# A change to a kernel

A Trainium2 kernel in Tile for eight cores. Each change is traced through the code before it is run; then its result is given, and at the end why.

## The inputs

From the reference program:

~~~python
kernel_name = 'mk_sandwich_d1_jaxref_r4_2e5e98'
~~~

The reference program's inputs, by name, type and shape, before any split over the cores:

~~~text
L0_attn_hidden: bfloat16 [8, 512, 256]
L0_attn_norm1_w: bfloat16 [256]
L0_attn_norm2_w: bfloat16 [256]
L0_attn_g_wq: bfloat16 [256, 256]
L0_attn_g_kv_down: bfloat16 [256, 64]
L0_attn_g_k_up: bfloat16 [64, 64]
L0_attn_g_v_up: bfloat16 [64, 64]
L0_attn_g_wo: bfloat16 [256, 256]
L0_attn_l_wq: bfloat16 [256, 256]
L0_attn_l_wk: bfloat16 [256, 64]
L0_attn_l_wv: bfloat16 [256, 64]
L0_attn_l_wo: bfloat16 [256, 256]
L0_ffn_gate_w: bfloat16 [256, 8]
L0_ffn_w1: bfloat16 [8, 256, 1024]
L0_ffn_w2: bfloat16 [8, 1024, 256]
L0_ffn_w3: bfloat16 [8, 256, 1024]
~~~

## The kernel

This version passes the check below.

~~~python
from contextlib import ExitStack
import numpy as np
import ml_dtypes
from concourse import mybir
import concourse.bass as bass
F = mybir.dt.float32
R = mybir.dt.float32r
B = mybir.dt.bfloat16
ALU = mybir.AluOpType
ACT = mybir.ActivationFunctionType
AX = mybir.AxisListType
CORES = ("core_a", "core_b", "hbm")
def input_shard_spec():
    return {"L0_attn_hidden": (CORES, None, None)}
def _consts():
    r = np.arange(128)
    f = np.zeros((128, 512), np.float32)
    f[:, 0:128] = np.eye(128)
    f[r, 128 + 128 + r // 32] = 1.0 / 32.0
    f[:, 384:512] = (r[:, None] // 32 == r[None] // 32) & (r[:, None] % 16 == r[None] % 16)
    sel = np.zeros((32, 640), np.float32)
    for t in range(5):
        for g in range(4):
            sel[4 * t + g, 128 * t + 32 * g : 128 * t + 32 * g + 32] = 1.0
    tabs = np.zeros((128, 1024), np.float32)
    for li, base in enumerate((1e6, 1e4)):
        inv = (1.0 / np.float32(base) ** (np.arange(0, 16, 2, dtype=np.float32) / np.float32(16))).astype(np.float32)
        fr = np.arange(512, dtype=np.float32)[None, :] * inv[:, None]
        c, s = np.cos(fr.astype(np.float64)), np.sin(fr.astype(np.float64))
        tab = np.zeros((32, 512))
        for d in range(16):
            tab[d] = c[d // 2]
            tab[16 + d] = -s[d // 2] if d % 2 == 0 else s[d // 2]
        tabs[:, 512 * li : 512 * li + 512] = np.tile(tab, (4, 1))
    k = np.arange(128)[:, None]
    q = np.arange(192)[None, :]
    m = np.zeros((128, 992), np.float32)
    m[:, 448:576] = q[:, :128] > k
    m[:, 576:704] = 1.0
    m[:, 704:832] = np.eye(128)
    m[:, 832:992] = np.arange(160)[None]
    m[:, 320:448] = ((q >= k) & (q - k < 64))[:, :128]
    m[:, 0:128] = (q[:, :128] >= k)
    m[:, 128:320] = (q >= k) & (q - k < 64)
    return f, sel, tabs, m.astype(ml_dtypes.bfloat16)
def kernel(tc, ins, outs):
    nc = tc.nc
    cf, cs_, ctb, cm = _consts()
    cf_d = nc.inline_tensor(cf, name="cst_f")
    csel_d = nc.inline_tensor(cs_, name="cst_s")
    ctab_d = nc.inline_tensor(ctb, name="cst_t")
    cm_d = nc.inline_tensor(cm, name="cst_m")
    I = {k[3:]: v for k, v in ins.items()}
    G, V, S, T = nc.gpsimd, nc.vector, nc.scalar, nc.tensor
    with ExitStack() as es:
        P = es.enter_context(tc.sbuf_pool(name="sb", bufs=1))
        x = P.tile([128, 4, 256], B, name="x")
        mk = P.tile([128, 992], B, name="mk")
        w1 = P.tile([128, 8, 2, 1024], B, name="w1")
        w3 = P.tile([128, 8, 2, 1024], B, name="w3")
        w2 = P.tile([128, 8, 8, 256], B, name="w2")
        gw_b = P.tile([128, 2, 8], B, name="gw_b")
        bias = P.tile([128, 4], F, name="bias")
        tmp4 = P.tile([128, 4], F, name="tmp4")
        tmp4b = P.tile([128, 4], F, name="tmp4b")
        h = P.tile([128, 4, 256], F, name="h")
        xn = P.tile([128, 4, 256], F, name="xn")
        xsb = P.tile([128, 4, 256], B, name="xsb")
        posm = P.tile([128, 4, 8], F, name="posm")
        gmb = P.tile([128, 4, 8], B, name="gmb")
        yo = P.tile([128, 4, 256], B, name="yo")
        fl = P.tile([128, 8], F, name="fl")
        good = P.tile([128, 8], F, name="good")
        flag = P.tile([1, 1], mybir.dt.int32, name="flag")
        V.memset(bias[:, 0:1], 1e-5)
        V.memset(bias[:, 1:2], 1e-6)
        V.memset(bias[:, 2:3], -4.0)
        V.memset(bias[:, 3:4], 1e-11)
        V.memset(fl[:], 0.0)
        def attention(safe):
            with ExitStack() as ph:
                attention_body(safe, ph)
        def attention_body(safe, ph):
            sfx = "r" if safe else ""
            Q = ph.enter_context(tc.sbuf_pool(name="at" + sfx, bufs=1))
            Q2 = ph.enter_context(tc.sbuf_pool(name="at2" + sfx, bufs=2))
            PS = ph.enter_context(tc.psum_pool(name="ps" + sfx, bufs=1))
            big = lambda: PS.tile([128, 2, 512], F, name="big", tag="big", bufs=2)
            acc = lambda: PS.tile([128, 512], F, name="acc", tag="acc", bufs=2)
            ndt = lambda: PS.tile([128, 512], F, name="nd", tag="nd", bufs=2)
            S.preload_act_table_set("natural_log_exp_and_others")
            xv = I["attn_hidden"][0].rearrange("(t p) d -> p t d", p=128)
            if not safe:
                nc.sync.dma_start(out=x[:, 0:2], in_=xv[:, 0:2])
                S.dma_start(out=x[:, 2:4], in_=xv[:, 2:4])
            wq_b = Q.tile([128, 2, 2, 256], B, name="wq_b")
            nc.sync.dma_start(out=wq_b[:, 0], in_=I["attn_g_wq"][:, :].rearrange("(k p) n -> p k n", p=128))
            cs = Q.tile([128, 512], R, name="cs")
            G.dma_start(out=cs[:], in_=cf_d[:, :])
            kvd_b = Q.tile([128, 2, 64], B, name="kvd_b")
            nc.sync.dma_start(out=kvd_b[:], in_=I["attn_g_kv_down"][:, :].rearrange("(k p) n -> p k n", p=128))
            nw = Q.tile([128, 2, 2], B, name="nw")
            nc.sync.dma_start(out=nw[:, 0, :], in_=I["attn_norm1_w"][:].rearrange("(k p) -> p k", p=128))
            up_b = Q.tile([64, 2, 64], B, name="up_b")
            nc.sync.dma_start(out=up_b[:, 0, :], in_=I["attn_g_k_up"][:, :])
            nc.sync.dma_start(out=up_b[:, 1, :], in_=I["attn_g_v_up"][:, :])
            tabs = Q.tile([128, 2, 512], F, name="tabs")
            S.dma_start(out=tabs[:, 0], in_=ctab_d[:, 0:512])
            sel = Q.tile([32, 5, 128], R, name="sel")
            G.dma_start(out=sel[:], in_=csel_d[:, :].rearrange("p (t c) -> p t c", t=5))
            if not safe:
                S.dma_start(out=mk[:], in_=cm_d[:, :])
            S.dma_start(out=tabs[:, 1], in_=ctab_d[:, 512:1024])
            wo_b = Q.tile([128, 2, 2, 256], B, name="wo_b")
            for li, nm in enumerate(("attn_g_wo", "attn_l_wo")):
                for g in range(4):
                    nc.sync.dma_start(out=wo_b[32 * g : 32 * g + 32, li], in_=I[nm][64 * g : 64 * g + 64, :].rearrange("(pr r) n -> r pr n", r=32))
            nc.sync.dma_start(out=nw[:, 1, :], in_=I["attn_norm2_w"][:].rearrange("(k p) -> p k", p=128))
            nc.sync.dma_start(out=wq_b[:, 1], in_=I["attn_l_wq"][:, :].rearrange("(k p) n -> p k n", p=128))
            lkv_b = Q.tile([128, 2, 2, 64], B, name="lkv_b")
            nc.sync.dma_start(out=lkv_b[:, 0], in_=I["attn_l_wk"][:, :].rearrange("(k p) n -> p k n", p=128))
            nc.sync.dma_start(out=lkv_b[:, 1], in_=I["attn_l_wv"][:, :].rearrange("(k p) n -> p k n", p=128))
            if not safe:
                nc.sync.dma_start(out=gw_b[:], in_=I["ffn_gate_w"][:, :].rearrange("(k p) e -> p k e", p=128))
                for e in range(8):
                    nc.sync.dma_start(out=w1[:, e], in_=I["ffn_w1"][e].rearrange("(k p) f -> p k f", p=128))
                    nc.sync.dma_start(out=w3[:, e], in_=I["ffn_w3"][e].rearrange("(k p) f -> p k f", p=128))
                    nc.sync.dma_start(out=w2[:, e], in_=I["ffn_w2"][e].rearrange("(k p) d -> p k d", p=128))
            ident = cs[:, 0:128].bitcast(F)
            zsum = cs[:, 128:384]
            psm = cs[:, 384:512]
            nwf = Q.tile([128, 2, 2], F, name="nwf")
            wqc = Q.tile([128, 2, 4, 2, 128], R, name="wqc")
            kvd = Q.tile([128, 2, 128], R, name="kvd")
            kupc = Q.tile([64, 128], R, name="kupc")
            vup = Q.tile([64, 64], R, name="vup")
            wkc = Q.tile([128, 2, 128], R, name="wkc")
            wv = Q.tile([128, 2, 64], R, name="wv")
            wo = Q.tile([128, 2, 2, 256], R, name="wo")
            zz = Q.tile([128, 2, 64], F, name="zz")
            vp = Q.tile([128, 2, 4, 4, 48], B, name="vp")
            onp = Q.tile([128, 48], B, name="onp")
            G.memset(zz[:], 0.0)
            G.memset(vp[:], 0.0)
            G.memset(onp[:], 0.0)
            G.memset(onp[:, 16:32], 1.0)
            G.tensor_copy(kvd[:, :, 64:128], zz[:])
            def rotcols(dst, src):
                d = dst.rearrange("p a n (h c) -> p a n h c", h=2)
                G.tensor_copy(d[:, :, :, 0], src)
                dr = d[:, :, :, 1].rearrange("p a n (i two) -> p a n i two", two=2)
                sr = src.rearrange("p a n (i two) -> p a n i two", two=2)
                for w in range(2):
                    G.tensor_copy(dr[:, :, :, :, w], sr[:, :, :, :, 1 - w])
            def wq_build(li):
                rotcols(
                    wqc[:, li].rearrange("p t k (g c) -> p t (k g) c", g=4),
                    wq_b[:, li].rearrange("p k (g t d) -> p t (k g) d", g=4, t=4),
                )
            def v4(ap):
                return ap.rearrange("p (a g c) -> p a g c", a=1, g=4)
            epsI = Q.tile([128, 128], R, name="epsI")
            G.tensor_scalar(epsI[:], cs[:, 0:128].bitcast(F), 1e-6, None, ALU.mult)
            wq_build(0)
            G.tensor_copy(kvd[:, :, 0:64], kvd_b[:])
            G.tensor_copy(nwf[:, 0], nw[:, 0])
            rotcols(v4(kupc[:]), v4(up_b[:, 0]))
            G.tensor_copy(vup[:], up_b[:, 1])
            G.tensor_copy(wo[:, 0], wo_b[:, 0])
            def ln_stats(src, nm):
                mv = Q.tile([128, 4, 2], F, name=nm + "_mv")
                for t in range(4):
                    st = Q2.tile([128, V.BN_STATS_DIM], F, name="bnst")
                    V.bn_stats(out=st[:], in_=src[:, t, :])
                    V.bn_aggr(out=mv[:, t, :], in_=st[:])
                return mv
            mv = ln_stats(x, "ln0")
            eb = Q.tile([128, 4], F, name="eb")
            ebr = Q.tile([128, 4, 128], R, name="ebr")
            rv = Q.tile([128, 4], F, name="rv")
            rstd = Q.tile([128, 4], F, name="rstd0")
            for t in range(4):
                V.tensor_scalar(xn[:, t], x[:, t], mv[:, t, 0:1], None, ALU.subtract)
            G.tensor_scalar(eb[:], mv[:, :, 1], 1.0 + 1e-6, 1e-11, ALU.mult, ALU.add)
            G.tensor_copy(ebr[:], eb[:].unsqueeze(2).to_broadcast([128, 4, 128]))
            rsq(rv[:], mv[:, :, 1], bias[:, 3:4], tmp4b[:], 1.0 + 1e-6)
            rsq(rstd[:], mv[:, :, 1], bias[:, 0:1], tmp4[:])
            for t in range(4):
                G.tensor_scalar(h[:, t], xn[:, t], rstd[:, t : t + 1], None, ALU.mult)
            onerow = am = None
            if safe:
                onerow = Q.tile([128, 128], R, name="onerow")
                am = Q.tile([128, 3, 128], F, name="am")
                G.memset(am[:], 0.0)
                for g in range(4):
                    G.memset(am[32 * g : 32 * g + 1, 1], 1.0)
                G.tensor_copy(onerow[:], am[:, 1])
                G.affine_select(out=am[:, 2], in_=am[:, 0], pattern=[[1, 128]], compare_op=ALU.is_ge, fill=-1e30, base=-65, channel_multiplier=-1)
                G.affine_select(out=am[:, 0], in_=am[:, 0], pattern=[[-1, 128]], compare_op=ALU.is_ge, fill=-1e30, base=0, channel_multiplier=1)
                G.affine_select(out=am[:, 1], in_=am[:, 0], pattern=[[1, 128]], compare_op=ALU.is_ge, fill=-1e30, base=63, channel_multiplier=-1)
            def row_maxima(li, qcr, t):
                cols = Q.tile([128, 4, 128], F, name="mxc", tag="mxc")
                V.memset(cols[:], 0.0)
                for i in range(4):
                    for g in range(4):
                        r = slice(32 * g, 32 * g + 32)
                        k0 = 0 if li == 0 else max(0, 128 * i - 128)
                        n = 128 * i + 128 - k0
                        ps = acc()
                        T.matmul(ps[:, 0:n], qcr[r, t, 128 * i : 128 * i + 128], qcr[r, 4, k0 : k0 + n], start=True, stop=True)
                        sm = Q2.tile([128, 512], F, name="sm", tag="sm", bufs=1)
                        if n > 128 and li == 0:
                            V.tensor_copy(sm[:, 0 : n - 128], ps[:, 0 : n - 128])
                        elif n > 128:
                            V.tensor_add(sm[:, 0:128], ps[:, 0:128], am[:, 2])
                        V.tensor_add(sm[:, n - 128 : n], ps[:, n - 128 : n], am[:, li])
                        V.tensor_reduce(out=cols[:, i, 32 * g : 32 * g + 1], in_=sm[:, 0:n], axis=AX.X, op=ALU.max)
                pt = acc()
                for i in range(4):
                    T.transpose(pt[:, 128 * i : 128 * i + 128], cols[:, i], ident)
                negmax = Q.tile([128, 512], R, name="negmax", tag="negmax")
                V.tensor_scalar(negmax[:], pt[:], -1.0, None, ALU.mult)
                return negmax
            EXP = dict(func=ACT.Exp, bias=0.0 if safe else bias[:, 2:3], scale=0.25)
            def layer(li, src, h, after_xt=None):
                xt = Q.tile([128, 2, 512], R, name="xt", tag="xt")
                for kt in range(2):
                    ps = acc()
                    for t in range(4):
                        T.transpose(ps[:, 128 * t : 128 * t + 128], src[:, t, 128 * kt : 128 * kt + 128], ident)
                    if kt == 0:
                        S.activation(out=xt[:, kt], in_=ps[:], func=ACT.Copy, scale=nwf[:, li, kt : kt + 1])
                    else:
                        V.tensor_scalar(xt[:, kt], ps[:], nwf[:, li, kt : kt + 1], None, ALU.mult)
                if after_xt:
                    after_xt()
                tab = tabs[:, li]
                qcr = Q.tile([128, 5, 512], R, name="qc", tag="qc")
                qc = qcr[:].bitcast(F)
                kb = acc()
                misc = big()
                q23 = big()
                qb = [ndt()[:], ndt()[:], q23[:, 0], q23[:, 1]]
                def qproj(t):
                    for kt in range(2):
                        T.matmul(qb[t], wqc[:, li, t, kt], xt[:, kt], start=kt == 0, stop=kt == 1)
                def square(t):
                    sq = Q2.tile([128, 512], R, name="sq", tag="sq", bufs=3)
                    S.activation(out=sq[:], in_=kb[:] if t == 4 else qb[t], func=ACT.Square)
                    return sq
                def meansq(dst, t, sq, first, last):
                    if first:
                        for u in range(4):
                            T.matmul(dst[:, 128 * u : 128 * u + 128], ebr[:, u], epsI[:], start=u == 0, stop=False, skip_group_check=True)
                    off = 128 - 4 * t
                    T.matmul(dst, zsum[:, off : off + 128], sq[:], start=False, stop=last, skip_group_check=True)
                def rsqrt_rows(ss, nm):
                    rt = Q.tile([32, 512], F, name="rt" + nm)
                    rs = Q.tile([32, 512], R, name="rs" + nm)
                    S.activation(out=rt[:], in_=ss[0:32], func=ACT.Ln, bias=bias[0:32, 1:2])
                    S.activation(out=rs[:], in_=rt[:], func=ACT.Exp, scale=-0.5)
                    return rs
                def bcast(t, rs):
                    bc = acc()
                    T.matmul(bc[:], sel[0:20, t], rs[0:20], start=True, stop=True)
                    return bc
                def rope(t):
                    V.tensor_mul(qcr[:, t], qb[t], tab)
                psl = latT = None
                if li == 0:
                    psl = acc()
                    for kt in range(2):
                        T.matmul(psl[:], kvd[:, kt], xt[:, kt], start=kt == 0, stop=kt == 1)
                    latT = Q.tile([64, 512], R, name="latT")
                    S.activation(out=latT[:], in_=psl[0:64], func=ACT.Copy)
                    qproj(0)
                    T.matmul(kb[:], kupc[:], latT[:], start=True, stop=True)
                else:
                    for kt in range(2):
                        T.matmul(kb[:], wkc[:, kt], xt[:, kt], start=kt == 0, stop=kt == 1)
                    qproj(0)
                qproj(1)
                kc = Q2.tile([128, 512], R, name="kc", bufs=1)
                sq0 = [(0, square(0))]
                V.tensor_mul(kc[:], kb[:], tab)
                sq0.append((4, square(4)))
                rope(0)
                sq0.append((1, square(1)))
                kr = acc()
                T.matmul(kr[:], psm, kc[:], start=True, stop=True)
                qproj(2)
                ssa = misc[:, 0]
                for n, (t, sq) in enumerate(sq0):
                    meansq(ssa, t, sq, n == 0, n == 2)
                rsa = rsqrt_rows(ssa, "a")
                V.tensor_copy(qcr[:, 4], kr[:])
                qproj(3)
                sq2 = [(2, square(2)), (3, square(3))]
                psv = misc[:, 1]
                for t in range(4):
                    if li == 0:
                        T.matmul(psv[:, 64 * t : 64 * t + 64], latT[:, 128 * t : 128 * t + 128], vup[:], start=True, stop=True)
                    else:
                        for kt in range(2):
                            T.matmul(psv[:, 64 * t : 64 * t + 64], xt[:, kt, 128 * t : 128 * t + 128], wv[:, kt], start=kt == 0, stop=kt == 1)
                V.tensor_tensor(vp[:, li, :, :, 16:32], psv[:, 0:256].rearrange("p (t g d) -> p t g d", t=4, g=4), rv[:].unsqueeze(2).unsqueeze(3).to_broadcast([128, 4, 4, 16]), ALU.mult)
                for t in (4, 0):
                    bc = bcast(t, rsa)
                    V.tensor_mul(qcr[:, t], qc[:, t], bc[:])
                rope(1)
                rope(2)
                rope(3)
                ssb = None
                rsb = None
                if safe:
                    ssb = acc()
                    for m_, (t_, sq) in enumerate(sq2):
                        meansq(ssb[:], t_, sq, m_ == 0, m_ == 1)
                    rsb = rsqrt_rows(ssb, "b")
                    for t in (1, 2, 3):
                        bc = bcast(t, rsa if t == 1 else rsb)
                        V.tensor_mul(qcr[:, t], qc[:, t], bc[:])
                at = Q.tile([128, 2, 512], R, name="at", tag="at")
                wid = (512, 384, 256, 128) if li == 0 else (192, 192, 192, 128)
                segs = ((0,), (1,), (2, 3)) if li == 0 else ((0, 1), (2, 3))
                NS = len(segs)
                nd = {}
                negmax = {}
                def score(t, si, blk, pt):
                    js = segs[si]
                    if safe and si == 0 and blk == 0:
                        negmax[t] = row_maxima(li, qcr, t)
                    sc = big()
                    o = 0
                    for j in js:
                        for b in range(2):
                            r = slice(64 * blk + 32 * b, 64 * blk + 32 * b + 32)
                            T.matmul(sc[:, b, o : o + wid[j]], qcr[r, 4, 128 * j : 128 * j + 128], qcr[r, t, 128 * j : 128 * j + wid[j]], start=True, stop=not safe)
                            if safe:
                                T.matmul(sc[:, b, o : o + wid[j]], onerow[r, :], negmax[t][r, 128 * j : 128 * j + wid[j]], start=False, stop=True)
                        o += wid[j]
                    S.activation(out=pt[:, 2 * blk : 2 * blk + 2, 0:o], in_=sc[:, :, 0:o], **EXP)
                def mask(si, pt):
                    js = segs[si]
                    if li == 0 and len(js) == 1:
                        pm, m = pt[:, :, 0:128], mk[:, 0:128].unsqueeze(1).to_broadcast([128, 4, 128])
                    elif li == 0:
                        pm = pt[:].rearrange("p g (u c) -> p g u c", u=2)[:, :, :, 0:128]
                        m = mk[:, 0:128].unsqueeze(1).unsqueeze(1).to_broadcast([128, 4, 2, 128])
                    elif si == 0:
                        pm = pt[:].rearrange("p g (u c) -> p g u c", u=2)
                        m = mk[:, 128:320].unsqueeze(1).unsqueeze(1).to_broadcast([128, 4, 2, 192])
                    else:
                        pm, m = pt[:, :, 0:320], mk[:, 128:448].unsqueeze(1).to_broadcast([128, 4, 320])
                    V.tensor_mul(pm, pm, m)
                def pv(t, si, pt, i):
                    pr, tt = t // 2, t % 2
                    if (tt, si, i) == (0, 0, 0):
                        nd[pr] = (ndt(), ndt())
                    lo = 16 if tt == 0 else 0
                    o = 0
                    for j in segs[si]:
                        q0, w = 128 * j, wid[j]
                        for g in range(4):
                            lhs = vp[:, li, j, g, lo : lo + 32] if i == 1 else onp[:, lo : lo + 32]
                            T.matmul(nd[pr][i][32 * g : 32 * g + 32, q0 : q0 + w], lhs, pt[:, g, o : o + w], start=(tt, j) == (0, 0), stop=(tt, j) == (1, 3), skip_group_check=True)
                        o += w
                lds = [Q2.tile([128, 512], F, name="ld", tag="ld", bufs=2) for _ in range(2)]
                def guard(pr):
                    if not safe:
                        V.tensor_reduce(out=fl[:, 2 * li + pr : 2 * li + pr + 1], in_=lds[pr][:], axis=AX.X, op=ALU.max, apply_absolute_value=True)
                def finish(pr, c0, c1):
                    den, num = nd[pr]
                    ld = lds[pr]
                    rec = Q2.tile([128, 512], F, name="rec", bufs=1)
                    S.activation(out=ld[:, c0:c1], in_=den[:, c0:c1], func=ACT.Ln)
                    S.activation(out=rec[:, c0:c1], in_=ld[:, c0:c1], func=ACT.Exp, scale=-1.0)
                    V.tensor_mul(at[:, pr, c0:c1], num[:, c0:c1], rec[:, c0:c1])
                LAG = 0 if safe else 2
                steps = [(t, si) for t in range(4) for si in range(NS)]
                pts = {}
                for n in range(len(steps) + LAG):
                    old = steps[n - LAG] if n >= LAG else None
                    if n < len(steps):
                        t, si = steps[n]
                        pt = pts[n] = Q2.tile([128, 4, 512 if li == 0 else 384], B, name="pt", tag="pt", bufs=2 if safe else 4)
                        score(t, si, 0, pt)
                    if old:
                        pv(*old, pts[n - LAG], 0)
                    if n == 0 and not safe:
                        ssb = acc()
                        for m_, (t_, sq) in enumerate(sq2):
                            meansq(ssb[:], t_, sq, m_ == 0, m_ == 1)
                    if n < len(steps):
                        score(t, si, 1, pt)
                        mask(si, pt)
                    if n == 0 and not safe:
                        bc = bcast(1, rsa)
                        V.tensor_mul(qcr[:, 1], qc[:, 1], bc[:])
                    if old:
                        pv(*old, pts[n - LAG], 1)
                        if old == (1, NS - 1):
                            finish(0, 0, 512)
                            guard(0)
                    if n == 0 and not safe:
                        rsb = rsqrt_rows(ssb, "b")
                    if n < len(steps) and t in (1, 2) and si == 0 and not safe:
                        bc = bcast(t + 1, rsb)
                        V.tensor_mul(qcr[:, t + 1], qc[:, t + 1], bc[:])
                pos = []
                for half in range(2):
                    finish(1, 256 * half, 256 * half + 256)
                    po = acc()
                    pos.append(po)
                    for t2 in range(2):
                        t = 2 * half + t2
                        for pr in range(2):
                            T.matmul(po[:, 256 * t2 : 256 * t2 + 256], at[:, pr, 128 * t : 128 * t + 128], wo[:, li, pr], start=pr == 0, stop=pr == 1)
                for half in range(2):
                    V.tensor_add(h[:, 2 * half : 2 * half + 2], h[:, 2 * half : 2 * half + 2], pos[half][:].rearrange("p (t d) -> p t d", t=2))
                return guard
            ENG = {mybir.EngineType.PE, mybir.EngineType.Activation, mybir.EngineType.DVE}
            with tc.manual_schedule(engines=ENG):
                guard0 = layer(0, xn, h)
                wq_build(1)
                for kt in range(2):
                    rotcols(v4(wkc[:, kt]), v4(lkv_b[:, 0, kt]))
                G.tensor_copy(wv[:], lkv_b[:, 1])
                G.tensor_copy(nwf[:, 1], nw[:, 1])
                G.tensor_copy(wo[:, 1], wo_b[:, 1])
                ss1 = Q.tile([128, 4], F, name="ss1")
                sqj = Q.tile([128, 256], F, name="sqj")
                eb1 = Q.tile([128, 4], F, name="eb1")
                def stats():
                    guard0(1)
                    for t in range(4):
                        S.activation(out=sqj[:], in_=h[:, t], func=ACT.Square, accum_out=ss1[:, t : t + 1])
                    G.tensor_scalar(eb1[:], ss1[:], 1.0 / 256.0, 1e-6, ALU.mult, ALU.add)
                    G.tensor_copy(ebr[:], eb1[:].unsqueeze(2).to_broadcast([128, 4, 128]))
                    rsq(rv[:], ss1[:], bias[:, 1:2], tmp4[:], 1.0 / 256.0)
                layer(1, h, h, stats)(1)
            def ln_apply(out, src, mv, rs_):
                for t in range(4):
                    V.tensor_scalar(out[:, t], src[:, t], mv[:, t, 0:1], rs_[:, t : t + 1], ALU.subtract, ALU.mult)
            mv1 = ln_stats(h, "ln1")
            rs1 = Q.tile([128, 4], F, name="rs1")
            rsq(rs1[:], mv1[:, :, 1], bias[:, 0:1], tmp4[:])
            ln_apply(h, h, mv1, rs1)
            V.tensor_add(h[:], h[:], x[:])
            mv2 = ln_stats(h, "ln2")
            rs2 = Q.tile([128, 4], F, name="rs2")
            rsq(rs2[:], mv2[:, :, 1], bias[:, 0:1], tmp4[:])
            ln_apply(xn, h, mv2, rs2)
            S.activation(out=xsb[:], in_=xn[:], func=ACT.Copy)
            gw = Q.tile([128, 2, 8], F, name="gw")
            G.tensor_copy(gw[:], gw_b[:])
            xsT = Q.tile([128, 2, 512], F, name="xsT", tag="xt")
            for kt in range(2):
                ps = acc()
                for t in range(4):
                    nc.tensor.transpose(ps[:, 128 * t : 128 * t + 128], xn[:, t, 128 * kt : 128 * kt + 128], ident)
                if kt == 0:
                    S.activation(out=xsT[:, kt], in_=ps[:], func=ACT.Copy)
                else:
                    V.tensor_copy(xsT[:, kt], ps[:])
            pl = acc()
            for t in range(4):
                for kt in range(2):
                    nc.tensor.matmul(pl[:, 8 * t : 8 * t + 8], xsT[:, kt, 128 * t : 128 * t + 128], gw[:, kt], start=kt == 0, stop=kt == 1)
            lg = Q.tile([128, 4, 8], F, name="lg")
            V.tensor_copy(lg[:], pl[:, 0:32].rearrange("p (t e) -> p t e", t=4))
            mx = Q.tile([128, 4, 8], F, name="mx")
            mi = Q.tile([128, 4, 8], mybir.dt.uint32, name="mi")
            for t in range(4):
                V.max(out=mx[:, t], in_=lg[:, t])
                V.max_index(out=mi[:, t], in_max=mx[:, t], in_values=lg[:, t])
            mif = Q.tile([128, 4, 2], F, name="mif")
            V.tensor_copy(mif[:], mi[:, :, 0:2])
            iota8 = mk[:, 832:840].unsqueeze(1).to_broadcast([128, 4, 8])
            oh1 = Q.tile([128, 4, 8], F, name="oh1")
            oh2 = Q.tile([128, 4, 8], F, name="oh2")
            V.tensor_tensor(oh1[:], iota8, mif[:, :, 0:1].to_broadcast([128, 4, 8]), ALU.is_equal)
            V.tensor_tensor(oh2[:], iota8, mif[:, :, 1:2].to_broadcast([128, 4, 8]), ALU.is_equal)
            selb = Q.tile([128, 4, 8], B, name="selb")
            V.tensor_add(selb[:], oh1[:], oh2[:])
            pp = acc()
            for t in range(4):
                for u in range(t + 1):
                    nc.tensor.matmul(pp[:, 8 * t : 8 * t + 8], mk[:, 448:576] if u == t else mk[:, 576:704], selb[:, u], start=u == 0, stop=u == t)
            dl = Q.tile([128, 4, 1], F, name="dl")
            V.tensor_sub(dl[:], mx[:, :, 1:2], mx[:, :, 0:1])
            S.activation(out=dl[:], in_=dl[:], func=ACT.Exp)
            g1 = Q.tile([128, 4, 1], F, name="g1")
            V.tensor_scalar(g1[:], dl[:], 1.0, None, ALU.add)
            V.reciprocal(g1[:], g1[:])
            V.tensor_mul(dl[:], dl[:], g1[:])
            V.tensor_mul(oh1[:], oh1[:], g1[:].to_broadcast([128, 4, 8]))
            V.tensor_mul(oh2[:], oh2[:], dl[:].to_broadcast([128, 4, 8]))
            V.tensor_add(gmb[:], oh1[:], oh2[:])
            V.scalar_tensor_tensor(posm[:], pp[:, 0:32].rearrange("p (t e) -> p t e", t=4), 1.0, selb[:], ALU.add, ALU.mult)
            V.tensor_scalar(posm[:], posm[:], -1.0, None, ALU.add)
            if not safe:
                V.tensor_reduce(out=fl[:, 4:5], in_=posm[:], axis=AX.XY, op=ALU.max)
        def rsq(out, in_, beps, tmp, scale=1.0):
            S.activation(out=tmp, in_=in_, func=ACT.Ln, bias=beps, scale=scale)
            S.activation(out=out, in_=tmp, func=ACT.Exp, scale=-0.5)
        def raise_flag(W2, PA):
            V.tensor_scalar(good[:, 0:4], fl[:, 0:4], 60.0, None, ALU.is_le)
            V.tensor_scalar(good[:, 4:5], fl[:, 4:5], 159.5, None, ALU.is_le)
            one = W2.tile([128, 1], F, name="one", bufs=1)
            V.memset(one[:], 1.0)
            ps = PA.tile([128, 257], F, name="yp", tag="m", bufs=2)
            T.matmul(ps[0:1, 0:5], one[:], good[:, 0:5], start=True, stop=True)
            fs = W2.tile([1, 1], F, name="fs", bufs=1)
            V.tensor_reduce(out=fs[:], in_=ps[0:1, 0:5], axis=AX.X, op=ALU.add)
            V.tensor_copy(flag[:], fs[:])
        def experts(safe):
            with ExitStack() as xs:
                experts_body(safe, xs)
        def experts_body(safe, xs):
            sfx = "r" if safe else ""
            W2 = xs.enter_context(tc.sbuf_pool(name="wk" + sfx, bufs=2, reuse_waits="tile"))
            PA = xs.enter_context(tc.psum_pool(name="pa" + sfx, bufs=1))
            oacc = [PA.tile([128, 2, 256], F, name="oacc%d" % i) for i in range(2)]
            CAP = 160
            ib = mk[:, 704:832]
            hts, ohs = [], []
            def combine(c, first, last):
                ct, yb = c
                for t in range(4):
                    nc.tensor.matmul(oacc[t // 2][:, t % 2], ct[:, 128 * t : 128 * t + 128], yb[:], start=first and t % 2 == 0, stop=last, skip_group_check=True)
            def window():
                for e in range(8):
                    oh = W2.tile([128, 4, CAP], B, name="oh", tag="oh", bufs=8)
                    for t in range(4):
                        V.tensor_scalar(oh[:, t], mk[:, 832:992], posm[:, t, e : e + 1], None, ALU.is_equal)
                    ohs.append(oh)
                    xg = PA.tile([128, 2, CAP], F, name="xg", tag="m", bufs=2)
                    for kt in range(2):
                        for t in range(4):
                            nc.tensor.matmul(xg[:, kt], xsb[:, t, 128 * kt : 128 * kt + 128], oh[:, t], start=t == 0, stop=t == 3)
                    xgb = W2.tile([128, 2, CAP], B, name="xgb")
                    S.activation(out=xgb[:], in_=xg[:], func=ACT.Copy)
                    hT = W2.tile([128, 8, CAP], B, name="hT", tag="hT", bufs=8)
                    hts.append(hT)
                    for f0 in (0, 3, 6):
                        nf = min(3, 8 - f0)
                        pa = PA.tile([128, 3, CAP], F, name="pa", tag="pa", bufs=2)
                        pb = PA.tile([128, 3, CAP], F, name="pb", tag="pb", bufs=2)
                        for dst, w in ((pa, w1), (pb, w3)):
                            for f in range(nf):
                                for kt in range(2):
                                    c0 = 128 * (f0 + f)
                                    nc.tensor.matmul(dst[:, f], w[:, e, kt, c0 : c0 + 128], xgb[:, kt], start=kt == 0, stop=kt == 1)
                        sa = W2.tile([128, 3, CAP], B, name="sa")
                        S.activation(out=sa[:, 0:nf], in_=pa[:, 0:nf], func=ACT.Silu)
                        V.tensor_mul(hT[:, f0 : f0 + nf], sa[:, 0:nf], pb[:, 0:nf])
                    ctp = PA.tile([128, 512], B, name="ctp", tag="m", bufs=2)
                    for t in range(4):
                        nc.tensor.transpose(ctp[:, 128 * t : 128 * t + 128], oh[:, t, 0:128], ib)
                    ct = W2.tile([128, 512], B, name="ct")
                    V.tensor_copy(ct[:], ctp[:])
                    yp = PA.tile([128, 257], F, name="yp", tag="m", bufs=2)
                    for t in range(4):
                        nc.tensor.matmul(yp[:, 256:257], oh[:, t, 0:128], gmb[:, t, e : e + 1], start=t == 0, stop=t == 3)
                    for f in range(8):
                        nc.tensor.matmul(yp[:, 0:256], hT[:, f, 0:128], w2[:, e, f], start=f == 0, stop=f == 7, skip_group_check=True)
                    gs = W2.tile([128, 1], F, name="gs")
                    V.tensor_copy(gs[:], yp[:, 256:257])
                    yb = W2.tile([128, 256], B, name="yb")
                    S.activation(out=yb[:], in_=yp[:, 0:256], func=ACT.Copy, scale=gs[:])
                    combine((ct, yb), e == 0 and not safe, False)
                    if e == 2 and not safe:
                        raise_flag(W2, PA)
                    if e % 4 == 3:
                        es4 = range(e - 3, e + 1)
                        ctp = PA.tile([128, 512], B, name="ctp", tag="m", bufs=2)
                        for t in range(4):
                            for k4, ee in enumerate(es4):
                                nc.tensor.transpose(ctp[32 * k4 : 32 * k4 + 32, 128 * t : 128 * t + 128], ohs[ee][:, t, 128:160], ib)
                        ct = W2.tile([128, 512], B, name="ct")
                        V.tensor_copy(ct[:], ctp[:])
                        yp = PA.tile([128, 257], F, name="yp", tag="m", bufs=2)
                        for t in range(4):
                            for k4, ee in enumerate(es4):
                                nc.tensor.matmul(yp[32 * k4 : 32 * k4 + 32, 256:257], ohs[ee][:, t, 128:160], gmb[:, t, ee : ee + 1], start=t == 0, stop=t == 3, skip_group_check=True)
                        for f in range(8):
                            for k4, ee in enumerate(es4):
                                nc.tensor.matmul(yp[32 * k4 : 32 * k4 + 32, 0:256], hts[ee][:, f, 128:160], w2[:, ee, f], start=f == 0, stop=f == 7, skip_group_check=True)
                        gs = W2.tile([128, 1], F, name="gs")
                        V.tensor_copy(gs[:], yp[:, 256:257])
                        yb = W2.tile([128, 256], B, name="yb")
                        S.activation(out=yb[:], in_=yp[:, 0:256], func=ACT.Copy, scale=gs[:])
                        combine((ct, yb), False, e == 7 and not safe)
            tc.keep_in_program_order(S.preload_act_table_set("silu_and_others"))
            if not safe:
                window()
            else:
                zt = W2.tile([128, 512], B, name="zt", bufs=1)
                V.memset(zt[:], 0.0)
                for i in range(2):
                    T.matmul(oacc[i][:].rearrange("p t d -> p (t d)"), zt[:, 0:128], zt[:], start=True, stop=False, skip_group_check=True)
                with tc.For_i(0, 4):
                    window()
                    V.tensor_scalar(posm[:], posm[:], -float(CAP), None, ALU.add)
            mv3 = W2.tile([128, 4, 2], F, name="mv3")
            for t in range(4):
                st = W2.tile([128, V.BN_STATS_DIM], F, name="bnst")
                V.bn_stats(out=st[:], in_=oacc[t // 2][:, t % 2])
                V.bn_aggr(out=mv3[:, t, :], in_=st[:])
            tc.keep_in_program_order(S.preload_act_table_set("natural_log_exp_and_others"))
            rs3 = W2.tile([128, 4], F, name="rs3")
            rsq(rs3[:], mv3[:, :, 1], bias[:, 0:1], tmp4[:])
            for t in range(4):
                V.tensor_scalar(xn[:, t], oacc[t // 2][:, t % 2], mv3[:, t, 0:1], rs3[:, t : t + 1], ALU.subtract, ALU.mult)
            V.tensor_add(yo[:], xn[:], h[:])
        attention(False)
        experts(False)
        redo = nc.values_load(flag[0:1, 0:1], min_val=0, max_val=640)
        with tc.If(redo != 640, preferred_fallthrough_block=False):
            attention(True)
            experts(True)
        W3 = es.enter_context(tc.sbuf_pool(name="ex", bufs=1))
        every = W3.tile([128, 8, 1024], B, name="every", bufs=1)
        with tc.collective(replica_groups=[list(range(8))], shared_outs=[every[:]], sems=1) as cc:
            (recv,) = cc.sems
            cc.remote_dma_broadcast_einops(every[:], yo[:].rearrange("p t d -> p (t d)"), remote_sem=recv, repeat="R p f -> S p R f")
            cc.wait_inc(recv, 16, acquire=[every[:]])
        nc.sync.dma_start(out=outs[0][:, :, :].rearrange("b (t p) d -> p b t d", p=128), in_=every[:].rearrange("p b (t d) -> p b t d", t=4))
~~~

## The check

Each version is built for the chip and then run in the instruction-level simulator with its race detector on. The run must end, and the outputs must be finite and agree with the reference within bounds. A version can fail by a data race, a semaphore race, a deadlock, NaN or inf, wrong values, a read of memory that it has not written, or a refusal by the build. The simulator fills memory that was never written with NaN and refuses most reads of bytes that still belong to an earlier tile. Tile gives a tile its slot at its first write; tiles of one tag take their slots in the order in which the code first writes them, while other ready work may be reordered; a deadlock over slots is found when the kernel is built.

## Change 1, to the kernel above

~~~diff
--- before.py
+++ after.py
@@ -617,7 +617,7 @@
         attention(False)
         experts(False)
         redo = nc.values_load(flag[0:1, 0:1], min_val=0, max_val=640)
-        with tc.If(redo != 640, preferred_fallthrough_block=False):
+        with tc.If(redo == 640, preferred_fallthrough_block=False):
             attention(True)
             experts(True)
         W3 = es.enter_context(tc.sbuf_pool(name="ex", bufs=1))
~~~

### Trace

1. One hunk. `with tc.If(redo != 640, ...)` becomes `with tc.If(redo == 640, ...)`. No buffer, tag, shape or semaphore is edited. It alters which values of `redo` run `attention(True)` and `experts(True)`. `redo` comes from `flag[0:1, 0:1]`.

2. What value does `flag` hold? `good[:, 0:4]` is 1.0 where the log-denominator magnitude is at most 60. `good[:, 4:5]` is 1.0 where the largest position is at most 159.5. The matmul with `one` sums 128 partitions into 5 columns and the reduce adds them: 5 × 128 = 640 when all is well. So 640 means the fast path is good. After the change a good run enters the safe path, and a bad run keeps the fast result.

3. Does re-running by itself damage the inputs? `x` and `mk` are loaded only under `if not safe` and neither is overwritten later, so both are intact. `w1`, `w3`, `w2` and `gw_b` also stay. `xn`, `h`, `xsb`, `posm` and `gmb` are rebuilt from `x`. `yo` is written again by the second `experts`. At this level the second pass would only cost time; its body still needs tracing, because it now executes.

4. Safe masks. `am[:, 2]` keeps j - p - 65 >= 0, which is 128 + p - j < 64 for the previous block. `am[:, 0]` keeps p >= j, and `am[:, 1]` adds p - j <= 63. `onerow` copies ones at rows 0, 32, 64, 96 before `am[:, 1]` is rewritten. These agree with the window of 64.

5. `row_maxima`: `cols` is memset, then column 32g gets the row maximum; the transpose puts it on row 32g of `pt`, and `negmax` negates it. In `score` the first matmul has `start=True, stop=not safe`, and `onerow[r, :]` times `negmax[t][r, ...]` accumulates next in the same columns before another segment's start. The Trainium skill's page on PSUM says a start clears the written bits of the whole bank in the quadrants written; the earlier segment is already complete, so nothing is lost.

6. Step loop with `LAG = 0 if safe else 2`. Fast path: at n = 2, `old = steps[0]`, whose `pt` received blocks 0 and 1 and its mask at n = 0. That order is sound.

7. Safe path, li = 0, n = 0: `old = steps[n - LAG] if n >= LAG else None` is `steps[0]` = (0, 0) at once. In code order:
   - `score(0, 0, 0, pt)` writes `pt[:, 0:2, 0:512]` only, through `pt[:, 2 * blk : 2 * blk + 2, 0:o]`.
   - `pv(*old, pts[n - LAG], 0)` runs `for g in range(4)` and reads `pt[:, g, 0:512]` for g = 0, 1, 2, 3.
   - only afterwards come `score(t, si, 1, pt)`, which writes `pt[:, 2:4]`, and `mask(si, pt)`.

8. Is `pt[:, 2:4]` written by anything earlier? `pt` is a fresh tile made in this very step; there is no memset, and the mask comes later. The code order makes the den matmuls for g = 2 and 3 precede the writes, and dependencies follow that order, with PE held to it under `tc.manual_schedule`. So the read meets bytes this tile has never written: fresh NaN or leftovers of earlier tiles in space used by the first pass. The den for g = 0 and 1 would also be unmasked, a wrong value in itself. A middle trip (n = 3) and the last repeat the pattern, with slots possibly reused from older `pt` tiles.

9. Does the drawn input really enter the block? If `redo` were not 640 there, the earlier version would have run this same safe path with the same premature read, yet it passes. So `redo` is 640 and the new condition is true.

10. `experts(True)`: `oacc` is zeroed by a start matmul and `posm` drops by 160 per trip; no earlier fault is visible there. The build already handled both bodies, so no new refusal or slot cycle arises from the comparison.

11. Weighing: the certain first fault is the den matmul reading `pt[:, 2]` before `score(..., 1, pt)` writes it. Non-finite or wrong denominators would only be its consequences. The forecast is a refused read of unwritten or foreign bytes.

Verdict before the run: it reads memory that it has not written, or goes out of bounds (chance of passing: 4 in 100).

### Result

The version read memory that it had not written, or went out of bounds.

~~~text
concourse.bass_interp.WorkerFailure: Worker process crashed during simulation: 1 (exit code 1), 2 (exit code 1), 3 (exit code 1), 4 (exit code 1), 5 (exit code 1), 6 (exit code 1), 7 (exit code 1), 8 (exit code 1)
Worker 1 raised RuntimeError: Attempt to read data for sbuf tensor pt_2304 (id: 271) accessed memory that's potentially conflicting with
- pt_915 (line 386, id: 110)
~~~

## Trying a fix

Steps 7 and 8 found it: `pt_2304` (id 271) is the safe-pass tile read early, and its unwritten bytes likely still belong to `pt_915` (line 386, id 110). The repair must place both score blocks and the mask before `pv`; a safe `LAG` of 1 does that.

~~~diff
--- before.py
+++ after.py
@@ -377,5 +377,5 @@
                     S.activation(out=rec[:, c0:c1], in_=ld[:, c0:c1], func=ACT.Exp, scale=-1.0)
                     V.tensor_mul(at[:, pr, c0:c1], num[:, c0:c1], rec[:, c0:c1])
-                LAG = 0 if safe else 2
+                LAG = 1 if safe else 2
                 steps = [(t, si) for t in range(4) for si in range(NS)]
                 pts = {}
~~~

With `LAG` at 1, step n scores and masks tile n while `pv` reads tile n - 1, finished a step earlier. Two tiles are live, matching `bufs=2`; tile n + 1 follows both reads of n - 1, so no slot cycle is expected. `negmax`, `nd` and `finish` keep a sound order, and no space is added. The remaining risk is a second fault in the safe attention or the looped experts, which had never run; tracing them shows none. Chance of passing: 85 in 100.

The patched version passed the check.

The pass bears the cause out: with the safe `LAG` at 1, both safe bodies ran to the end with agreeing outputs on the drawn inputs; it was not run on a chip. The patch cures the order, keeps `redo == 640` and gives up nothing of the change. The forecast's "which had never run" is false for the safe attention up to the read of `pt_2304`, which the failing run had already reached. A bad run now skips the redo and keeps the fast result; the patch does not mend that, and the drawn inputs do not test it.

## Why change 1 failed

Except for a value that a loop carries from one trip to the next, a read of a tile must come in the code after the writes whose values it needs, over all the bytes that it reads. Dependencies follow code order, so, that case aside, a read placed before its writer does not wait for it. The rule applies within one step, where a lag of 0 makes the current tile the old one. Before the change, `redo != 640` kept these lines from running on the drawn inputs.

The code settles that a chip would be harmed on this path: the matmuls would sum stale and unmasked weights into the denominator.

The trace in hindsight. The forecast was right. Steps 7 and 8 decided it, by setting four groups read against two written. Step 9 inferred `redo` = 640 from the earlier pass, and the failing run bears that out by entering the block. Between step 8's "fresh NaN or leftovers", leftovers were met. Step 10's view of `experts(True)` holds on these inputs, since the patched version ran that body and passed.

To carry over. When a change to a condition makes a formerly skipped branch run, trace that branch with its own constants: a lag of 0 can put a read of a whole tile between the two writes that fill it.
